# A change to a kernel

A Trainium2 kernel in raw Bass. Each change is traced through the code before it is run; then its result is given, and at the end why.

## The inputs

From the reference program:

~~~python
kernel_name = 'mk_seq_postln_d1_jaxref_r8_20f42c'
_drawn_inputs = setup_inputs
def setup_inputs(seed: int=0):
    np.random.seed(seed)
    _w = jnp.asarray
    def _L0_attn_setup():
        import jax, jax.numpy as jnp
        import numpy as np
        import math
        B, T, E = (1, 256, 128)
        H = 16
        D = E // H
        L = 64
        key = jax.random.key(seed)
        ks = jax.random.split(key, 7)
        s = lambda fan: 1.0 / math.sqrt(fan)
        return {'hidden_states': jax.random.normal(ks[0], (B, T, E), dtype=jnp.float32), 'Wq': jax.random.normal(ks[1], (E, E), dtype=jnp.float32) * s(E), 'Wk_down': jax.random.normal(ks[2], (L, E), dtype=jnp.float32) * s(E), 'Wv_down': jax.random.normal(ks[3], (L, E), dtype=jnp.float32) * s(E), 'q_to_latent': jax.random.normal(ks[4], (H, D, L), dtype=jnp.float32) * s(D), 'v_up': jax.random.normal(ks[5], (H, L, D), dtype=jnp.float32) * s(L), 'Wout': jax.random.normal(ks[6], (E, E), dtype=jnp.float32) * s(E)}
    _L0_attn_in = _L0_attn_setup()
    def _L0_ffn_setup():
        import jax, jax.numpy as jnp
        import numpy as np
        FP8_MAX = 448.0
        SCALE = 1.0
        _FP8_DTYPE = getattr(jnp, 'float8_e4m3fn', jnp.float16)
        def quantize_e4m3(t, scale):
            return jnp.clip(t / scale, -FP8_MAX, FP8_MAX).astype(_FP8_DTYPE)
        key = jax.random.key(seed)
        kx, kw = jax.random.split(key)
        B, N, C, F = (8, 512, 128, 128)
        x = jax.random.normal(kx, (B, N, C), dtype=jnp.float32)
        weight = jax.random.normal(kw, (F, C), dtype=jnp.float32) * 0.02
        bias = jnp.zeros((F,), dtype=jnp.float32)
        return {'x': x, 'weight': weight, 'bias': bias}
    _L0_ffn_in = _L0_ffn_setup()
    _d = {'L0_attn_hidden_states': _L0_attn_in['hidden_states'], 'L0_attn_Wq': _L0_attn_in['Wq'], 'L0_attn_Wk_down': _L0_attn_in['Wk_down'], 'L0_attn_Wv_down': _L0_attn_in['Wv_down'], 'L0_attn_q_to_latent': _L0_attn_in['q_to_latent'], 'L0_attn_v_up': _L0_attn_in['v_up'], 'L0_attn_Wout': _L0_attn_in['Wout'], 'L0_ffn_weight': _L0_ffn_in['weight'], 'L0_ffn_bias': _L0_ffn_in['bias']}
    _x0 = _d['L0_attn_hidden_states']
    _d['L0_attn_hidden_states'] = jax.random.normal(jax.random.fold_in(jax.random.key(seed), 1), (1, 2048, 128), dtype=_x0.dtype)
    del _x0
    return _d
def setup_inputs(seed=0):
    import zlib
    import numpy as np
    out = dict(_drawn_inputs(seed))
    spreads = {'L0_ffn_bias': (0.0, 0.1)}
    factors = {}
    for name, (base, spread) in spreads.items():
        noise = np.random.default_rng([zlib.crc32(name.encode()), seed]).standard_normal(out[name].shape)
        drawn = base * np.exp(spread * noise) if base else spread * noise
        out[name] = jnp.asarray(drawn.astype(out[name].dtype))
    for name, factor in factors.items():
        out[name] = (out[name] * factor).astype(out[name].dtype)
    return out
~~~

## The kernel

This version passes the check below.

~~~python
import concourse.bass as bass
from concourse import mybir
from contextlib import ExitStack
def postln_block_kernel(nc, x, xT, wqT, wk_down, wv_down, q2lT, v_upT, woutT, ffn_wT, ffn_bias, out):
    f32, bf16, f16 = mybir.dt.float32, mybir.dt.bfloat16, mybir.dt.float16
    fp8 = mybir.dt.float8e4
    ALU, ACT, AX = mybir.AluOpType, mybir.ActivationFunctionType, mybir.AxisListType
    T, E = x.shape
    L = wk_down.shape[0]
    H = 16
    D = E // H
    BT = 128
    NB = T // BT
    CW = 512
    NC = T // CW
    BC = CW // BT
    PARTS = 3
    ROWS = PARTS * PARTS * D
    PAD = 96
    AUG = 128
    VW = 32
    SCALE = 1.0 / 8.0
    EPS = 1e-5
    assert L == 64 and ROWS == 72
    S_TILES = [(i, c, min(CW, (i + 1) * BT - c * CW)) for i in range(NB) for c in range(i // BC + 1)]
    NS = len(S_TILES)
    GROUPS = [[j] for j in range(2 * BC)] + [[8, 9], [10, 11], [12, 13, 14, 15]]
    NG = len(GROUPS)
    def tiles_of(js):
        out = []
        for n, j in enumerate(js):
            c0 = j // BC
            for c in range(c0, NC):
                o = (j - BC * c0) * BT if c == c0 else 0
                out.append((j, c, o, (n * (NC - c0) + c - c0) * CW))
        return out
    TILES = [tiles_of(js) for js in GROUPS]
    FIRST = [sum(len(t) for t in TILES[:n]) for n in range(NG + 1)]
    NT = FIRST[NG]
    UNROLL = 3
    S_RING, T_RING, P_RING = 3, 3, 3
    EARLY = 20
    assert NS == NT and H % UNROLL == 1 and sorted(sum(GROUPS, [])) == list(range(NB))
    with ExitStack() as ctx:
        def sb(name, shape, dt=f32):
            return ctx.enter_context(nc.sbuf_tensor(name, shape, dt))
        def sem(name):
            return ctx.enter_context(nc.semaphore(name))
        x_sb = sb("x_sb", [BT, NB, E])
        xT_sb = sb("xT_sb", [E, T])
        wqT_sb = sb("wqT_sb", [E, E])
        wk_sb = sb("wk_sb", [L, E])
        wv_sb = sb("wv_sb", [L, E])
        q2l_sb = sb("q2l_sb", [L, E])
        vup_sb = sb("vup_sb", [L, E])
        wout_sb = sb("wout_sb", [E, E])
        wf_sb = sb("wf_sb", [E, E])
        bias_sb = sb("bias_sb", [BT, E])
        wkh_sb = sb("wkh_sb", [E, E])
        wvh_sb = sb("wvh_sb", [E, E])
        full = sb("full", [E, 2, CW])
        rest = sb("rest", [E, 2, CW])
        q_parts = sb("q_parts", [E, PARTS, T], bf16)
        k_parts = sb("k_parts", [E, PARTS, T], bf16)
        q_aug = sb("q_aug", [AUG, UNROLL, T], bf16)
        k_aug = sb("k_aug", [AUG, UNROLL, T], bf16)
        v_all = sb("v_all", [BT, NB, E])
        v_head = sb("v_head", [BT, UNROLL, NB, VW])
        probs = sb("probs", [BT, P_RING, T])
        ctx_sb = sb("ctx_sb", [BT, CW])
        heads = sb("heads", [BT, NB, E])
        tile_max = sb("tile_max", [BT, UNROLL, NB, BC])
        neg_max = sb("neg_max", [BT, NB])
        max_rest = sb("max_rest", [BT, NB])
        max_parts = sb("max_parts", [BT, PARTS, NB], bf16)
        max_rows = sb("max_rows", [PARTS * NB, BT], bf16)
        recip = sb("recip", [BT, NB])
        sel = sb("sel", [BT, BC, D + 1])
        ident_f = sb("ident_f", [BT, BT])
        ident_b = sb("ident_b", [BT, BT], bf16)
        mask = sb("mask", [BT, BT], bf16)
        w8 = sb("w8", [E, 2, E], fp8)
        w_t = sb("w_t", [E, 4, E])
        w_q = sb("w_q", [E, E], bf16)
        heads_t = sb("heads_t", [E, 2, CW])
        z = sb("z", [BT, NB, E])
        y = sb("y", [BT, NB, E])
        y8 = sb("y8", [BT, NB, E], fp8)
        y_b = sb("y_b", [BT, NB, E], bf16)
        y_t = sb("y_t", [E, 2, CW], bf16)
        f_h = sb("f_h", [BT, NB, E], f16)
        stats = sb("stats", [BT, 2, NB, 6])
        mv = sb("mv", [BT, 2, NB, 2])
        dev = sb("dev", [BT, 2, NB])
        rstd = sb("rstd", [BT, 2, NB])
        eps = sb("eps", [BT, 1])
        s_bank = [ctx.enter_context(nc.psum_tensor(f"s_bank{n}", [BT, CW], f32)) for n in range(S_RING)]
        t_bank = [ctx.enter_context(nc.psum_tensor(f"t_bank{n}", [BT, CW], f32)) for n in range(T_RING)]
        o_bank = ctx.enter_context(nc.psum_tensor("o_bank", [BT, CW], f32))
        misc = ctx.enter_context(nc.psum_tensor("misc", [BT, CW], f32))
        turned = misc[:, 0:NB * (D + 1)].rearrange("p (b d) -> p b d", d=D + 1)
        max_t = misc[0:PARTS * NB, 256:256 + BT // 2].bitcast(bf16)
        q_dram = nc.dram_tensor("q_parts_dram", [PARTS, E, T], bf16, kind="Internal").ap()
        k_dram = nc.dram_tensor("k_parts_dram", [H, PARTS * D, T], bf16, kind="Internal").ap()
        x_loaded = sem("x_loaded")
        w_loaded = sem("w_loaded")
        tail_loaded = sem("tail_loaded")
        constants = sem("constants")
        folded = sem("folded")
        folded_sb = sem("folded_sb")
        projected = sem("projected")
        evacuated = sem("evacuated")
        part1 = sem("part1")
        rest_done = sem("rest_done")
        part2 = sem("part2")
        part3 = sem("part3")
        parts_stored = sem("parts_stored")
        def head_sems(name):
            return [sem(f"{name}{b}") for b in range(UNROLL)]
        qk_loaded = head_sems("qk_loaded")
        max_loaded = head_sems("max_loaded")
        s_ready = head_sems("s_ready")
        s_reduced = head_sems("s_reduced")
        max_ready = head_sems("max_ready")
        max_split = head_sems("max_split")
        max_turned = head_sems("max_turned")
        max_copied = head_sems("max_copied")
        t_ready = head_sems("t_ready")
        t_exped = head_sems("t_exped")
        masked = head_sems("masked")
        v_ready = head_sems("v_ready")
        p_used = head_sems("p_used")
        o_copied = head_sems("o_copied")
        ctx_turned = head_sems("ctx_turned")
        normalised = head_sems("normalised")
        cleared = head_sems("cleared")
        HEAD_SEMS = [cleared, qk_loaded, max_loaded, s_ready, s_reduced, max_ready, max_split, max_turned, max_copied,
                     t_ready, t_exped, masked, v_ready, p_used, o_copied, ctx_turned, normalised]
        recip_ready = sem("recip_ready")
        t_h = sem("t_h")
        t_hsb = sem("t_hsb")
        t_attn = sem("t_attn")
        t_z = sem("t_z")
        t_stat = sem("t_stat")
        t_mv = sem("t_mv")
        t_dev = sem("t_dev")
        t_rstd = sem("t_rstd")
        t_y = sem("t_y")
        t_y8 = sem("t_y8")
        t_yb = sem("t_yb")
        t_yt = sem("t_yt")
        t_ytsb = sem("t_ytsb")
        t_f = sem("t_f")
        t_fh = sem("t_fh")
        t_w = sem("t_w")
        t_y8b = sem("t_y8b")
        stored = sem("stored")
        CONSTANTS = 11
        LOOPS = (H - 2) // UNROLL
        QK_LOADS, MAX_LOADS = 16 * 2 * PARTS, 16
        SPLIT_AFTER, TURN_MAX_AFTER = 7, 9
        block = ctx.enter_context(nc.Block())
        banks = s_bank + t_bank + [o_bank]
        @block.sync
        def _(sp):
            sp.dma_start(xT_sb[:], xT).then_inc(x_loaded, 16)
            sp.dma_start(wqT_sb[:], wqT).then_inc(w_loaded, 16)
            sp.dma_start(wk_sb[:], wk_down).then_inc(w_loaded, 16)
            sp.dma_start(wv_sb[:], wv_down).then_inc(w_loaded, 16)
            sp.dma_start(q2l_sb[:], q2lT).then_inc(w_loaded, 16)
            sp.dma_start(vup_sb[:], v_upT).then_inc(w_loaded, 16)
            for c in range(NC):
                cs = slice(c * CW, (c + 1) * CW)
                sp.wait_ge(part3, 2 * c + 1)
                sp.dma_start(q_dram[:, :, cs].rearrange("p e t -> e p t"),
                             q_parts[:, :, cs]).then_inc(parts_stored, 16)
                sp.wait_ge(part3, 2 * c + 2)
                for p in range(PARTS):
                    sp.dma_start(k_dram[:, p * D:(p + 1) * D, cs], k_parts[:, p, cs]).then_inc(parts_stored, 16)
            sp.wait_ge(parts_stored, 16 * 4 * NC)
            def load_head(h, b):
                for i in range(PARTS):
                    r = i * PARTS * D
                    sp.dma_start(k_aug[r:r + PARTS * D, b, :], k_dram[h, :, :]).then_inc(qk_loaded[b], 16)
                    q_rows = q_dram[i, bass.ds(h * D, D), :].rearrange("(o d) t -> o d t", o=1)
                    sp.dma_start(q_aug[r:r + PARTS * D, b, :],
                                 q_rows.broadcast_to([PARTS, D, T])).then_inc(qk_loaded[b], 16)
            def load_max(b):
                sp.wait_ge(max_copied[b], 1)
                sp.dma_start(q_aug[PAD:PAD + PARTS, b, :], max_rows[:]).then_inc(max_loaded[b], 16)
            sp.wait_ge(constants, CONSTANTS)
            load_head(0, 0)
            load_head(1, 1)
            load_max(0)
            def step(h, b, more):
                nxt, old = (b + 1) % UNROLL, (b + 2) % UNROLL
                if more:
                    sp.wait_ge(t_exped[b], FIRST[2] + 1)
                    sp.wait_ge(p_used[b], 2)
                    sp.wait_ge(v_ready[nxt], 1)
                    for sems in HEAD_SEMS:
                        sp.sem_clear(sems[old])
                    sp.sem_inc(cleared[b], 1)
                    load_head(h + 2, old)
                load_max(nxt)
            with sp.Fori(0, (H - 1) // UNROLL - 1) as it:
                for k in range(UNROLL):
                    step(it * UNROLL + k, k, True)
            for h in range(H - 1 - UNROLL, H - 1):
                step(h, h % UNROLL, h + 2 < H)
            sp.wait_ge(stored, 16 * NC)
        @block.gpsimd
        def _(pool):
            pool.dma_start(x_sb[:], x.rearrange("(b p) e -> p b e", p=BT)).then_inc(tail_loaded, 16)
            pool.dma_start(wout_sb[:], woutT).then_inc(tail_loaded, 16)
            pool.dma_start(wf_sb[:], ffn_wT).then_inc(tail_loaded, 16)
            pool.dma_start(bias_sb[:], ffn_bias.rearrange("(o e) -> o e", o=1).broadcast_to([BT, E])).then_inc(tail_loaded, 16)
            pool.memset(ident_f[:], 0.0).then_inc(constants, 1)
            pool.wait_ge(constants, 1)
            pool.affine_select(out=ident_f[:], in_=ident_f[:], compare_op=ALU.not_equal, fill=1.0,
                               base=0, pattern=[[-1, BT]], channel_multiplier=1).then_inc(constants, 1)
            pool.wait_ge(constants, 2)
            pool.tensor_copy(ident_b[:], ident_f[:]).then_inc(constants, 1)
            pool.wait_ge(constants, 3)
            pool.memset(mask[:], 0.0).then_inc(constants, 1)
            pool.wait_ge(constants, 4)
            pool.affine_select(out=mask[:], in_=mask[:], compare_op=ALU.is_ge, fill=-1e30,
                               base=0, pattern=[[-1, BT]], channel_multiplier=1).then_inc(constants, 1)
            pool.wait_ge(constants, 5)
            pool.memset(q_aug[64:128, :, :], 0.0).then_inc(constants, 1)
            pool.wait_ge(constants, 6)
            pool.memset(k_aug[64:128, :, :], 0.0).then_inc(constants, 1)
            pool.wait_ge(constants, 7)
            pool.memset(k_aug[PAD:128, :, :], 1.0).then_inc(constants, 1)
            pool.wait_ge(constants, 8)
            pool.memset(v_head[:], 0.0).then_inc(constants, 1)
            pool.wait_ge(constants, 9)
            pool.memset(v_head[:, :, :, D:D + 1], 1.0).then_inc(constants, 1)
            pool.wait_ge(constants, 10)
            pool.memset(eps[:], EPS).then_inc(constants, 1)
            pool.wait_ge(constants, 11)
            def copy_values(h, b):
                pool.tensor_copy(v_head[:, b, :, 0:D], v_all[:, :, bass.ds(h * D, D)]).then_inc(v_ready[b], 1)
            def split_max(b, first=False):
                done = max_split[b]
                pool.wait_ge(max_ready[b], 1)
                if not first:
                    pool.wait_ge(max_turned[(b + 2) % UNROLL], 1)
                pool.tensor_copy(max_parts[:, 0, :], neg_max[:]).then_inc(done, 1)
                pool.wait_ge(done, 1)
                pool.tensor_tensor(max_rest[:], neg_max[:], max_parts[:, 0, :], ALU.subtract).then_inc(done, 1)
                pool.wait_ge(done, 2)
                pool.tensor_copy(max_parts[:, 1, :], max_rest[:]).then_inc(done, 1)
                pool.wait_ge(done, 3)
                pool.tensor_tensor(max_parts[:, 2, :], max_rest[:], max_parts[:, 1, :], ALU.subtract).then_inc(done, 1)
            def mask_group(b, n):
                for k, (j, c, o, col) in enumerate(TILES[n]):
                    if c == j // BC:
                        pool.wait_ge(t_exped[b], FIRST[n] + k + 1)
                        d = probs[:, (b * NG + n) % P_RING, col + o:col + o + BT]
                        pool.affine_select(out=d, in_=d, compare_op=ALU.is_ge, fill=0.0, base=0,
                                           pattern=[[1, BT]], channel_multiplier=-1).then_inc(masked[b], 1)
            split_max(0, first=True)
            pool.wait_ge(evacuated, 2 * NC + NC)
            copy_values(0, 0)
            mask_group(0, 0)
            mask_group(0, 1)
            def step(h, b, more):
                nxt, old = (b + 1) % UNROLL, (b + 2) % UNROLL
                if more:
                    pool.wait_ge(p_used[old], NG)
                    copy_values(h + 1, nxt)
                for n in range(2, NG):
                    mask_group(b, n)
                    if more and n == SPLIT_AFTER:
                        split_max(nxt)
                if more:
                    mask_group(nxt, 0)
                    mask_group(nxt, 1)
            with pool.Fori(0, (H - 1) // UNROLL) as it:
                for k in range(UNROLL):
                    step(it * UNROLL + k, k, True)
            step(H - 1, (H - 1) % UNROLL, False)
        @block.scalar
        def _(act):
            for n in range(2 * NC):
                c, is_k = n // 2, n % 2
                parts, scale = (k_parts, 1.0) if is_k else (q_parts, SCALE)
                act.wait_ge(projected, n + 1)
                if n >= 2:
                    act.wait_ge(part3, n - 1)
                act.activation(full[:, n % 2, :], banks[n % 7][:], ACT.Copy, scale=scale).then_inc(part1, 1)
                act.activation(parts[:, 0, c * CW:(c + 1) * CW], banks[n % 7][:], ACT.Copy,
                               scale=scale).then_inc(evacuated, 1)
            for n in range(2 * NC, 3 * NC):
                act.wait_ge(projected, n + 1)
                c = n - 2 * NC
                act.activation(v_all[:, c * BC:(c + 1) * BC, :].rearrange("p b e -> p (b e)"),
                               banks[n % 7][:], ACT.Copy).then_inc(evacuated, 1)
            def exp_group(b, n, first=False):
                if n >= P_RING:
                    act.wait_ge(p_used[b], n - P_RING + 1)
                elif not first:
                    act.wait_ge(p_used[(b + 2) % UNROLL], NG + n - P_RING + 1)
                for k, (j, c, o, col) in enumerate(TILES[n]):
                    u = FIRST[n] + k
                    act.wait_ge(t_ready[b], u + 1)
                    act.activation(probs[:, (b * NG + n) % P_RING, col + o:col + CW],
                                   t_bank[(b * NT + u) % T_RING][:, o:CW], ACT.Exp).then_inc(t_exped[b], 1)
            def copy_sums(b):
                act.wait_ge(p_used[b], NG)
                act.activation(ctx_sb[:], o_bank[:], ACT.Copy).then_inc(o_copied[b], 1)
            exp_group(0, 0, first=True)
            exp_group(0, 1, first=True)
            def step(b, more, first=False):
                nxt = (b + 1) % UNROLL
                for n in range(2, NG):
                    exp_group(b, n)
                if more:
                    exp_group(nxt, 0)
                copy_sums(b)
                if more:
                    exp_group(nxt, 1)
            with act.Fori(0, (H - 1) // UNROLL) as it:
                for k in range(UNROLL):
                    step(k, True)
            step((H - 1) % UNROLL, False)
            for g in range(NC):
                act.wait_ge(t_h, g + 1)
                if g >= 2:
                    act.wait_ge(t_attn, g - 1)
                act.activation(heads_t[:, g % 2, :], s_bank[g % 2][:], ACT.Copy).then_inc(t_hsb, 1)
            for g in range(NC):
                act.wait_ge(t_mv, g + 1)
                act.activation(dev[:, 0, g * BC:(g + 1) * BC], mv[:, 0, g * BC:(g + 1) * BC, 1], ACT.Sqrt,
                               bias=eps[:]).then_inc(t_dev, 1)
            for g in range(NC):
                act.wait_ge(t_yt, g + 1)
                if g >= 2:
                    act.wait_ge(t_f, g - 1)
                act.activation(y_t[:, g % 2, :], s_bank[g % 2][:, 0:CW // 2].bitcast(bf16), ACT.Copy).then_inc(t_ytsb, 1)
                act.wait_ge(t_f, g + 1)
                act.activation(f_h[:, g * BC:(g + 1) * BC, :].rearrange("p b e -> p (b e)"),
                               t_bank[g % 2][:], ACT.Copy).then_inc(t_fh, 1)
            for g in range(NC):
                act.wait_ge(t_mv, NC + g + 1)
                act.activation(dev[:, 1, g * BC:(g + 1) * BC], mv[:, 1, g * BC:(g + 1) * BC, 1], ACT.Sqrt,
                               bias=eps[:]).then_inc(t_dev, 1)
            for g in range(NC):
                act.wait_ge(t_y, NC + g + 1)
                act.dma_start(out[g * CW:(g + 1) * CW, :].rearrange("(b p) e -> p b e", p=BT),
                              z[:, g * BC:(g + 1) * BC, :]).then_inc(stored, 16)
        @block.tensor
        def _(pe):
            pe.wait_ge(w_loaded, 16 * 5)
            pe.matmul(misc[:, 0:E], wk_sb[:], q2l_sb[:], start=True, stop=True)
            pe.matmul(misc[:, E:2 * E], wv_sb[:], vup_sb[:], start=True, stop=True).then_inc(folded, 1)
            pe.wait_ge(x_loaded, 16)
            for n in range(3 * NC):
                if n == 1:
                    pe.wait_ge(folded_sb, 1)
                if n >= 7:
                    pe.wait_ge(evacuated, n - 6)
                if n < 2 * NC:
                    c = n // 2
                    w = wkh_sb if n % 2 else wqT_sb
                    mm = pe.matmul(banks[n % 7][:], w[:], xT_sb[:, c * CW:(c + 1) * CW], start=True, stop=True)
                else:
                    c = n - 2 * NC
                    for b in range(BC):
                        t = c * CW + b * BT
                        mm = pe.matmul(banks[n % 7][:, b * BT:(b + 1) * BT], xT_sb[:, t:t + BT], wvh_sb[:],
                                       start=True, stop=True)
                mm.then_inc(projected, 1)
            def max_tile(b, u, first=False):
                i, c, w = S_TILES[u]
                diagonal = c == i // BC
                bank = s_bank[(b * NS + u) % S_RING]
                if u >= S_RING:
                    pe.wait_ge(s_reduced[b], u - S_RING + 1)
                elif not first:
                    pe.wait_ge(s_reduced[(b + 2) % UNROLL], NS + u - S_RING + 1)
                mm = pe.matmul(bank[:, 0:w], q_aug[0:PAD, b, i * BT:(i + 1) * BT],
                               k_aug[0:PAD, b, c * CW:c * CW + w], start=True, stop=not diagonal)
                if diagonal:
                    mm = pe.matmul(bank[:, w - BT:w], ident_b[:], mask[:], start=False, stop=True)
                mm.then_inc(s_ready[b], 1)
            def score_tile(b, n, k, first=False):
                j, c, o, col = TILES[n][k]
                u = FIRST[n] + k
                if u >= T_RING:
                    pe.wait_ge(t_exped[b], u - T_RING + 1)
                elif not first:
                    pe.wait_ge(t_exped[(b + 2) % UNROLL], NT + u - T_RING + 1)
                pe.matmul(t_bank[(b * NT + u) % T_RING][:, o:CW], k_aug[:, b, j * BT:(j + 1) * BT],
                          q_aug[:, b, c * CW + o:(c + 1) * CW], start=True, stop=True).then_inc(t_ready[b], 1)
            def score_group(b, n, max_tiles, first=False):
                for k in range(len(TILES[n])):
                    score_tile(b, n, k, first)
                    if max_tiles:
                        max_tile(*max_tiles.pop(0))
            def value_group(b, n, first=False):
                if n == 0 and not first:
                    pe.wait_ge(o_copied[(b + 2) % UNROLL], 1)
                pe.wait_ge(t_exped[b], FIRST[n + 1])
                for m, j in enumerate(GROUPS[n]):
                    pe.wait_ge(masked[b], j + 1)
                    c0 = j // BC
                    cols = probs[:, (b * NG + n) % P_RING, m * (NC - c0) * CW:(m + 1) * (NC - c0) * CW]
                    cols = cols.rearrange("p (c q t) -> p c q t", q=BC, t=BT)
                    sums = o_bank[:].rearrange("p (c t) -> p c t", t=BT)
                    for q in range(BC):
                        lo = c0 if BC * c0 + q >= j else c0 + 1
                        if lo < NC:
                            mm = pe.matmul(sums[q * VW:(q + 1) * VW, lo:NC, :], v_head[:, b, j, :],
                                           cols[:, lo - c0:, q, :], start=j == 0, stop=LAST_KEYS[q, lo] == j)
                mm.then_inc(p_used[b], 1)
            LAST_KEYS = {(q, NC - 1): BC * (NC - 1) + q for q in range(BC)}
            LAST_KEYS.update({(q, c): None for q in range(BC) for c in range(NC - 1)})
            def turn_sums(b):
                pe.wait_ge(o_copied[b], 1)
                for c in range(NC):
                    mm = pe.matmul(turned[:, c * BC:(c + 1) * BC, :].rearrange("p b d -> p (b d)"),
                                   ctx_sb[:, c * BT:(c + 1) * BT], sel[:].rearrange("p b d -> p (b d)"),
                                   start=True, stop=True)
                mm.then_inc(ctx_turned[b], 1)
            def turn_max(b):
                pe.wait_ge(max_split[b], 4)
                pe.transpose(max_t, max_parts[:].rearrange("p a b -> p (a b)"), ident_b[:]).then_inc(max_turned[b], 1)
            pe.wait_ge(evacuated, 3 * NC)
            pe.wait_ge(qk_loaded[0], QK_LOADS)
            for u in range(NS):
                max_tile(0, u, first=True)
            pe.wait_ge(qk_loaded[1], QK_LOADS)
            early = [(1, u) for u in range(EARLY)]
            for _ in range(6):
                max_tile(*early.pop(0))
            turn_max(0)
            while len(early) > 8:
                max_tile(*early.pop(0))
            pe.wait_ge(max_loaded[0], MAX_LOADS)
            score_group(0, 0, early, first=True)
            score_group(0, 1, early, first=True)
            def step(b, more, more2, first=False):
                nxt, old = (b + 1) % UNROLL, (b + 2) % UNROLL
                tiles = [(nxt, u) for u in range(EARLY, NS)] if more else []
                tiles += [(old, u) for u in range(EARLY)] if more2 else []
                pe.wait_ge(v_ready[b], 1)
                for n in range(NG):
                    if n == 1:
                        pe.wait_ge(normalised[old], 1)
                    value_group(b, n)
                    if n + 2 < NG:
                        if n + 2 == SPLIT_AFTER and more2:
                            pe.wait_ge(cleared[b], 1)
                        if n + 2 == SPLIT_AFTER + 1 and more2:
                            pe.wait_ge(qk_loaded[old], QK_LOADS)
                        score_group(b, n + 2, tiles)
                        if n + 2 == TURN_MAX_AFTER and more:
                            turn_max(nxt)
                    elif more:
                        if n + 2 == NG:
                            pe.wait_ge(max_loaded[nxt], MAX_LOADS)
                        score_group(nxt, n + 2 - NG, tiles)
                assert not tiles
                if more:
                    pe.wait_ge(max_copied[nxt], 1)
                turn_sums(b)
            with pe.Fori(0, LOOPS) as it:
                for k in range(UNROLL):
                    step(k, True, True)
            for h in range(LOOPS * UNROLL, H):
                step(h % UNROLL, h + 1 < H, h + 2 < H)
            for g in range(NC):
                pe.wait_ge(normalised[(H - 1) % UNROLL], 1)
                if g >= 2:
                    pe.wait_ge(t_hsb, g - 1)
                for b in range(BC):
                    mm = pe.transpose(s_bank[g % 2][:, b * BT:(b + 1) * BT], heads[:, g * BC + b, :], ident_f[:])
                mm.then_inc(t_h, 1)
                pe.wait_ge(t_hsb, g + 1)
                if g >= 2:
                    pe.wait_ge(t_z, g - 1)
                if g == 0:
                    pe.wait_ge(tail_loaded, 64)
                for b in range(BC):
                    mm = pe.matmul(t_bank[g % 2][:, b * BT:(b + 1) * BT], heads_t[:, g % 2, b * BT:(b + 1) * BT],
                                   wout_sb[:], start=True, stop=True)
                mm.then_inc(t_attn, 1)
            pe.wait_ge(t_w, 11)
            for g in range(NC):
                pe.wait_ge(t_yb, g + 1)
                if g >= 2:
                    pe.wait_ge(t_ytsb, g - 1)
                for b in range(BC):
                    mm = pe.transpose(s_bank[g % 2][:, b * BT // 2:(b + 1) * BT // 2].bitcast(bf16),
                                      y_b[:, g * BC + b, :], ident_b[:])
                mm.then_inc(t_yt, 1)
                pe.wait_ge(t_ytsb, g + 1)
                if g < 2:
                    pe.wait_ge(t_z, NC)
                else:
                    pe.wait_ge(t_fh, g - 1)
                for b in range(BC):
                    mm = pe.matmul(t_bank[g % 2][:, b * BT:(b + 1) * BT], y_t[:, g % 2, b * BT:(b + 1) * BT],
                                   w_q[:], start=True, stop=True)
                mm.then_inc(t_f, 1)
        @block.vector
        def _(dve):
            last = UNROLL - 1
            dve.memset(tile_max[:], -3.0e38).then_inc(p_used[last], NG)
            dve.memset(rstd[:, 0, :], 0.0).then_inc(o_copied[last], 1)
            dve.memset(recip[:], 0.0).then_inc(normalised[last], 1)
            dve.wait_ge(constants, 2)
            dve.tensor_copy(sel[:], ident_f[:].rearrange("p (q r) -> p q r", q=BC)[:, :, 0:D + 1]).then_inc(t_w, 1)
            dve.wait_ge(folded, 1)
            dve.tensor_copy(wkh_sb[:], misc[:, 0:E]).then_inc(t_w, 1)
            dve.wait_ge(t_w, 2)
            dve.tensor_copy(wvh_sb[:], misc[:, E:2 * E]).then_inc(folded_sb, 1)
            for n in range(2 * NC):
                c = n // 2
                parts = k_parts if n % 2 else q_parts
                cs = slice(c * CW, (c + 1) * CW)
                dve.wait_ge(evacuated, n + 1)
                dve.tensor_tensor(rest[:, n % 2, :], full[:, n % 2, :], parts[:, 0, cs],
                                  ALU.subtract).then_inc(rest_done, 1)
                dve.wait_ge(rest_done, n + 1)
                dve.tensor_copy(parts[:, 1, cs], rest[:, n % 2, :]).then_inc(part2, 1)
                dve.wait_ge(part2, n + 1)
                dve.tensor_tensor(parts[:, 2, cs], rest[:, n % 2, :], parts[:, 1, cs],
                                  ALU.subtract).then_inc(part3, 1)
            def reduce_tile(b, u):
                i, c, w = S_TILES[u]
                dve.wait_ge(s_ready[b], u + 1)
                dve.tensor_reduce(tile_max[:, b, i, c:c + 1], s_bank[(b * NS + u) % S_RING][:, 0:w], AX.X,
                                  ALU.max).then_inc(s_reduced[b], 1)
            def negate_max(b):
                dve.wait_ge(s_reduced[b], NS)
                dve.tensor_reduce(neg_max[:], tile_max[:, b], AX.X, ALU.max, negate=True).then_inc(max_ready[b], 1)
            def copy_max(b, first=False):
                if not first:
                    dve.wait_ge(max_loaded[(b + 2) % UNROLL], MAX_LOADS)
                dve.wait_ge(max_turned[b], 1)
                dve.tensor_copy(max_rows[:], max_t).then_inc(max_copied[b], 1)
            def normalise(h, b):
                dve.wait_ge(ctx_turned[b], 1)
                dve.reciprocal(recip[:], turned[:, :, D]).then_inc(recip_ready, 1)
                dve.wait_ge(recip_ready, 1)
                dve.sem_clear(recip_ready)
                dve.tensor_tensor(heads[:, :, bass.ds(h * D, D)], turned[:, :, 0:D],
                                  recip[:].rearrange("p (b o) -> p b o", o=1).broadcast_to([BT, NB, D]),
                                  ALU.mult).then_inc(normalised[b], 1)
            COPY_AT = 5
            for u in range(NS):
                reduce_tile(0, u)
            negate_max(0)
            for u in range(EARLY):
                if u == COPY_AT:
                    copy_max(0, first=True)
                reduce_tile(1, u)
            def step(h, b, more, more2):
                nxt, old = (b + 1) % UNROLL, (b + 2) % UNROLL
                if more:
                    for u in range(EARLY, NS):
                        reduce_tile(nxt, u)
                    negate_max(nxt)
                if more2:
                    for u in range(COPY_AT):
                        reduce_tile(old, u)
                if more:
                    copy_max(nxt)
                if more2:
                    for u in range(COPY_AT, EARLY):
                        reduce_tile(old, u)
                normalise(h, b)
            with dve.Fori(0, LOOPS) as it:
                for k in range(UNROLL):
                    step(it * UNROLL + k, k, True, True)
            for h in range(LOOPS * UNROLL, H):
                step(h, h % UNROLL, h + 1 < H, h + 2 < H)
            t_done = [2]
            def w_step(ins):
                ins.then_inc(t_w, 1)
                t_done[0] += 1
                dve.wait_ge(t_w, t_done[0])
            dve.wait_ge(tail_loaded, 64)
            w_step(dve.tensor_scalar(w_t[:, 0, :], wf_sb[:], 448.0, -448.0, ALU.min, ALU.max))
            w_step(dve.tensor_scalar(w_t[:, 1, :], wf_sb[:], 240.0, -240.0, ALU.min, ALU.max))
            w_step(dve.tensor_scalar(w8[:, 0, :], w_t[:, 1, :], 1.0, None, ALU.mult, saturate=False))
            w_step(dve.tensor_scalar(w8[:, 1, :], w_t[:, 0, :], 0.5, None, ALU.mult, saturate=False))
            w_step(dve.tensor_tensor(w_t[:, 2, :], w_t[:, 0, :], w_t[:, 0, :], ALU.mult))
            w_step(dve.tensor_scalar(w_t[:, 2, :], w_t[:, 2, :], 128.0 ** 2, None, ALU.is_ge))
            w_step(dve.scalar_tensor_tensor(out=w_t[:, 3, :], in0=w8[:, 1, :], scalar=2.0, in1=w8[:, 0, :],
                                            op0=ALU.mult, op1=ALU.subtract))
            w_step(dve.tensor_tensor(w_t[:, 1, :], w_t[:, 3, :], w_t[:, 2, :], ALU.mult))
            dve.tensor_tensor(w_q[:], w_t[:, 1, :], w8[:, 0, :], ALU.add).then_inc(t_w, 1)
            def layernorm(which, g, src, dst):
                base = which * NB + g * BC
                for b in range(g * BC, (g + 1) * BC):
                    dve.bn_stats(stats[:, which, b, :], src[:, b, :]).then_inc(t_stat, 1)
                for b in range(g * BC, (g + 1) * BC):
                    dve.wait_ge(t_stat, which * NB + b + 1)
                    ins = dve.bn_aggr(mv[:, which, b, :], stats[:, which, b, :])
                ins.then_inc(t_mv, 1)
            def normal(which, g, src, dst):
                gs = slice(g * BC, (g + 1) * BC)
                dve.wait_ge(t_dev, which * NC + g + 1)
                dve.reciprocal(rstd[:, which, gs], dev[:, which, gs]).then_inc(t_rstd, 1)
                dve.wait_ge(t_rstd, which * NC + g + 1)
                dve.wait_ge(t_mv, which * NC + g + 1)
                for b in range(g * BC, (g + 1) * BC):
                    ins = dve.tensor_scalar(dst[:, b, :], src[:, b, :], mv[:, which, b, 0:1], rstd[:, which, b:b + 1],
                                            ALU.subtract, ALU.mult)
                ins.then_inc(t_y, 1)
            for g in range(NC):
                gs = slice(g * BC, (g + 1) * BC)
                dve.wait_ge(t_attn, g + 1)
                dve.tensor_tensor(z[:, gs, :].rearrange("p b e -> p (b e)"), t_bank[g % 2][:],
                                  x_sb[:, gs, :].rearrange("p b e -> p (b e)"), ALU.add).then_inc(t_z, 1)
                dve.wait_ge(t_z, g + 1)
                layernorm(0, g, z, y)
            for g in range(NC):
                gs = slice(g * BC, (g + 1) * BC)
                normal(0, g, z, y)
                dve.wait_ge(t_y, g + 1)
                dve.tensor_copy(y8[:, gs, :], y[:, gs, :], saturate=False).then_inc(t_y8, 1)
                dve.wait_ge(t_y8, g + 1)
                dve.tensor_copy(y_b[:, gs, :], y8[:, gs, :]).then_inc(t_yb, 1)
                for b in range(g * BC, (g + 1) * BC):
                    ins = dve.tensor_tensor(y[:, b, :], y[:, b, :], bias_sb[:], ALU.add)
                ins.then_inc(t_y8b, 1)
            for g in range(NC):
                gs = slice(g * BC, (g + 1) * BC)
                dve.wait_ge(t_fh, g + 1)
                dve.wait_ge(t_y8b, g + 1)
                dve.tensor_tensor(y[:, gs, :], y[:, gs, :], f_h[:, gs, :], ALU.add).then_inc(t_z, 1)
                dve.wait_ge(t_z, NC + g + 1)
                layernorm(1, g, y, z)
            for g in range(NC):
                normal(1, g, y, z)
_INS = ["x", "xT", "wqT", "wk_down", "wv_down", "q2lT", "v_upT", "woutT", "ffn_wT", "ffn_bias"]
def kernel(L0_attn_hidden_states, L0_attn_Wq, L0_attn_Wk_down, L0_attn_Wv_down, L0_attn_q_to_latent,
           L0_attn_v_up, L0_attn_Wout, L0_ffn_weight, L0_ffn_bias):
    import numpy as np
    import concourse.bacc as bacc
    from concourse import mybir as _mybir
    from concourse.bass_utils import run_bass_kernel_spmd
    x = np.asarray(L0_attn_hidden_states)[0]
    T, E = x.shape
    H, D, L = L0_attn_q_to_latent.shape
    laid = {
        "x": x,
        "xT": x.T,
        "wqT": np.asarray(L0_attn_Wq).T,
        "wk_down": np.asarray(L0_attn_Wk_down),
        "wv_down": np.asarray(L0_attn_Wv_down),
        "q2lT": np.asarray(L0_attn_q_to_latent).reshape(H * D, L).T,
        "v_upT": np.asarray(L0_attn_v_up).transpose(1, 0, 2).reshape(L, H * D),
        "woutT": np.asarray(L0_attn_Wout).T,
        "ffn_wT": np.asarray(L0_ffn_weight).T,
        "ffn_bias": np.asarray(L0_ffn_bias),
    }
    nc = bacc.Bacc("TRN2", target_bir_lowering=False, num_devices=1)
    arrays, args = {}, []
    for name in _INS:
        a = np.ascontiguousarray(laid[name])
        arrays[f"in_{name}"] = a
        args.append(nc.dram_tensor(f"in_{name}", a.shape, _mybir.dt.from_np(a.dtype), kind="ExternalInput").ap())
    out = nc.dram_tensor("out", (T, E), _mybir.dt.from_np(x.dtype), kind="ExternalOutput").ap()
    postln_block_kernel(nc, *args, out)
    r = run_bass_kernel_spmd(nc, [arrays], core_ids=[0])
    return r.results[0]["out"].reshape(1, T, E)
~~~

## The check

Each version is built for the chip and then run in the instruction-level simulator with its race detector on. The run must end, and the outputs must be finite and agree with the reference within bounds. A version can fail by a data race, a semaphore race, a deadlock, NaN or inf, wrong values, a read of memory that it has not written, or a refusal by the build. The simulator fills memory that was never written with NaN and refuses most reads of bytes that still belong to an earlier tile. The race detector takes semaphore waits and drains, with what follows from them, as order. Queue order serves between TensorE's matmuls and transposes, except in the row-tile case below; on another engine it does not order a compute instruction's write after an earlier compute instruction's read, whatever the distance. It also counts as data races, when nothing orders them, two engines on one PSUM bank and 32-partition quadrant, reads included; two matmuls from different row tiles of one tiling mode into one bank and quadrant; and two Pool instructions in which different Q7 cores both read or both write the same 16 partitions, the cores being counted from each operand's start partition. A wait on an engine's compute instruction covers its earlier compute instructions. Most reads of SBUF or PSUM bytes last written under another tensor's name are refused, padding included.

## Change 1, to the kernel above

~~~diff
--- before.py
+++ after.py
@@ -24,6 +24,7 @@
     assert L == 64 and ROWS == 72
     S_TILES = [(i, c, min(CW, (i + 1) * BT - c * CW)) for i in range(NB) for c in range(i // BC + 1)]
     NS = len(S_TILES)
+    DIAGONALS = [u for u, (i, c, w) in enumerate(S_TILES) if c == i // BC]
     GROUPS = [[j] for j in range(2 * BC)] + [[8, 9], [10, 11], [12, 13, 14, 15]]
     NG = len(GROUPS)
     def tiles_of(js):
@@ -78,7 +79,8 @@
         sel = sb("sel", [BT, BC, D + 1])
         ident_f = sb("ident_f", [BT, BT])
         ident_b = sb("ident_b", [BT, BT], bf16)
-        mask = sb("mask", [BT, BT], bf16)
+        mask = sb("mask", [BT, CW])
+        masked_scores = sb("masked_scores", [BT, BC, CW])
         w8 = sb("w8", [E, 2, E], fp8)
         w_t = sb("w_t", [E, 4, E])
         w_q = sb("w_q", [E, E], bf16)
@@ -224,7 +226,7 @@
             pool.wait_ge(constants, 3)
             pool.memset(mask[:], 0.0).then_inc(constants, 1)
             pool.wait_ge(constants, 4)
-            pool.affine_select(out=mask[:], in_=mask[:], compare_op=ALU.is_ge, fill=-1e30,
+            pool.affine_select(out=mask[:, CW - BT:], in_=mask[:, CW - BT:], compare_op=ALU.is_ge, fill=-1e30,
                                base=0, pattern=[[-1, BT]], channel_multiplier=1).then_inc(constants, 1)
             pool.wait_ge(constants, 5)
             pool.memset(q_aug[64:128, :, :], 0.0).then_inc(constants, 1)
@@ -374,17 +376,13 @@
                 mm.then_inc(projected, 1)
             def max_tile(b, u, first=False):
                 i, c, w = S_TILES[u]
-                diagonal = c == i // BC
                 bank = s_bank[(b * NS + u) % S_RING]
                 if u >= S_RING:
                     pe.wait_ge(s_reduced[b], u - S_RING + 1)
                 elif not first:
                     pe.wait_ge(s_reduced[(b + 2) % UNROLL], NS + u - S_RING + 1)
-                mm = pe.matmul(bank[:, 0:w], q_aug[0:PAD, b, i * BT:(i + 1) * BT],
-                               k_aug[0:PAD, b, c * CW:c * CW + w], start=True, stop=not diagonal)
-                if diagonal:
-                    mm = pe.matmul(bank[:, w - BT:w], ident_b[:], mask[:], start=False, stop=True)
-                mm.then_inc(s_ready[b], 1)
+                pe.matmul(bank[:, 0:w], q_aug[0:PAD, b, i * BT:(i + 1) * BT],
+                          k_aug[0:PAD, b, c * CW:c * CW + w], start=True, stop=True).then_inc(s_ready[b], 1)
             def score_tile(b, n, k, first=False):
                 j, c, o, col = TILES[n][k]
                 u = FIRST[n] + k
@@ -532,8 +530,15 @@
             def reduce_tile(b, u):
                 i, c, w = S_TILES[u]
                 dve.wait_ge(s_ready[b], u + 1)
-                dve.tensor_reduce(tile_max[:, b, i, c:c + 1], s_bank[(b * NS + u) % S_RING][:, 0:w], AX.X,
-                                  ALU.max).then_inc(s_reduced[b], 1)
+                scores, top = s_bank[(b * NS + u) % S_RING][:, 0:w], tile_max[:, b, i, c:c + 1]
+                if c == i // BC:
+                    if i >= BC:
+                        dve.wait_ge(s_reduced[b], DIAGONALS[i - BC] + 1)
+                    ins = dve.tensor_tensor_reduce(masked_scores[:, i % BC, 0:w], scores, mask[:, CW - w:], 1.0, -3.0e38,
+                                                   ALU.add, ALU.max, top)
+                else:
+                    ins = dve.tensor_reduce(top, scores, AX.X, ALU.max)
+                ins.then_inc(s_reduced[b], 1)
             def negate_max(b):
                 dve.wait_ge(s_reduced[b], NS)
                 dve.tensor_reduce(neg_max[:], tile_max[:, b], AX.X, ALU.max, negate=True).then_inc(max_ready[b], 1)
~~~

### Trace

1. Hunks in order.
 - `DIAGONALS`: a Python list of tile indices with `c == i // BC`.
 - `mask` grows from bf16 [128,128] to f32 [128,512]; new SBUF tensor `masked_scores` f32 [128,4,512].
 - Pool `affine_select` now works on `mask[:, CW - BT:]`, columns 384 to 511.
 - `max_tile`: the identity-times-mask matmul goes; one matmul per tile, `stop=True`, incrementing `s_ready[b]`.
 - `reduce_tile`: diagonal tiles use `tensor_tensor_reduce` (scores from `s_bank`, mask from SBUF, out to `masked_scores`, accumulator to `tile_max`), with a new wait on `s_reduced[b]` when `i >= 4`. Other tiles keep `tensor_reduce`.

2. `S_TILES` by hand: rows i=0..3 have one tile each (u=0..3), i=4..7 two (u=4..11), i=8..11 three (u=12..23), i=12..15 four (u=24..39). NS=40. So `DIAGONALS` = 0,1,2,3,5,7,9,11,14,17,20,23,27,31,35,39. It has 16 entries, one per i, so `DIAGONALS[i - BC]` is the tile of row i-4. For i=15 it is entry 11, value 23. No index is out of range.

3. SBUF space. Bytes per partition, in declaration order: through `k_aug` 78848; `v_all` and `v_head` bring 93184; `probs` 117760; `ctx_sb` and `heads` 128000; the small max tensors, `recip`, `sel` and both identities 130224; the new `mask` 132272; `masked_scores` 140464; the fp8 weights, `w_t`, `w_q`, `heads_t` 147120; `z` and `y` 163504; the rest about 177076. The Trainium skill's SBUF page gives about 208 KiB usable, 212992 bytes. It fits with over 35000 to spare.

4. Mask contents. `pool.memset(mask[:], 0.0)` fills all 512 columns, then `pool.wait_ge(constants, 4)` orders the `affine_select`. Its pattern `[[-1, BT]]` with `channel_multiplier=1` keeps p - t >= 0 and fills -1e30 elsewhere, on 128 columns, matching out and in_. The count on `constants` is unchanged at 11. A diagonal tile has w = (i % 4 + 1)*128; `mask[:, CW - w:]` has w columns, zeros followed by the triangle in the last 128. For i=0, w=128: only the triangle. For i=5, w=256: 128 zeros then the triangle. For i=15, w=512: the whole buffer. This lands where the old matmul wrote, `bank[:, w - BT:w]`.

5. Is the mask written before the DVE reads it? The DVE itself waits only `constants` >= 2. Its first use follows `dve.wait_ge(s_ready[b], u + 1)`. That increment comes from a PE matmul after `pe.wait_ge(qk_loaded[0], QK_LOADS)`, whose DMAs SP issues after `sp.wait_ge(constants, CONSTANTS)`, value 11. Pool waits for each constant before the next one. The chain orders the read after both Pool writes.

6. Operand legality. The PSUM page allows a VectorE instruction one tensor input from PSUM; `scores` is the only one, with `mask` in SBUF. All operands are f32 and start at partition 0, so no differing quadrants arise. `masked_scores[:, i % BC, 0:w]`, `scores` and `mask[:, CW - w:]` all have shape [128,w]; `top` is [128,1]. The arguments read as scale 1.0, seed -3.0e38, add, then max, accumulator `top`. The Trainium skill does not give the builder's argument order for this call; the order used is consistent with that reading, and two operations plus an accumulator are in the form of a DVE instruction. That remains a residual risk.

7. Write after write on `masked_scores` within a head. Slot i % 4 is reused every four rows. For i=4 (u=5) the wait is `s_reduced[b]` >= 1; row 0's u=0 supplies it. For i=10 (u=20) it is >= 10; u=9 supplies the tenth. For i=15 (u=39) it is >= 24; u=23 supplies that. Every producer is earlier on the same DVE queue, so no wait can block for ever, and the count is reached only once that tile has completed.

8. The same slots across heads: i<4 takes no wait. Can head 1's u=0 overlap head 0's u=27 in slot 0? Between them stands `negate_max(0)` with `dve.wait_ge(s_reduced[b], NS)`, 40. In a middle `step`, the tiles `EARLY..39` of `nxt` are followed by `negate_max(nxt)`, again waiting 40, before `reduce_tile(old, 0)`. Heads never interleave their reduces otherwise: tiles 0..19 of one head end a step and 20..39 of that same head open the next. The reuse is ordered in all trips, the unrolled last ones included.

9. The new wait and the clears. SP clears `s_reduced[old]` after `p_used[b]` >= 2. The PE's value group 1 of that step waits `normalised[old]`, which the DVE increments after all waits of the old head. So the old waits precede the clear. Could a new-generation wait see the old value 40? The PE's score groups 2 to 6 hold 4+4+3+3+3=17 tiles, hence pop 17 maxima of `nxt`; `pe.wait_ge(cleared[b], 1)` precedes group 7. The last three maxima of `nxt` therefore follow the clear, and the DVE must see all 40 reductions before touching `old`. Its new waits come after the clear. Only the DVE increments this semaphore.

10. `tile_max` readiness. The DVE page says that an accumulator output is a second instruction, and warns that queue drain alone does not make a same-engine read safe. `negate_max` waits 40 increments of `s_reduced`, with the new instruction carrying one like the old. The initial memset of `tile_max` is earlier than the completed `t_w` waits, so the write after it is ordered. In a later head with the same b, the earlier `negate_max` read is ordered through `max_ready`, Pool's split, `max_turned` and `copy_max`'s wait.

11. PSUM. With the second matmul gone, the group is one instruction with `start=True, stop=True`, overwriting `bank[:, 0:w]`; nothing accumulates on stale bits. The PE reuses a bank only after `s_reduced` covers tile u-3: u=3 waits 1, u=39 waits 37, and u=0 of the next head waits 38 of the previous. The scores of the new instruction are read before its increment, so no bank is shared in time. `ident_b` is still produced and used by `turn_max`.

12. Values. Score plus -1e30 in fp32 gives about -1e30, below any real score, and the diagonal itself is kept, so every row has a finite maximum. The seed -3.0e38 is finite and loses to all of them. Unused `tile_max` entries stay -3.0e38. `masked_scores` is never read, so no stale byte enters.

13. Weighing. No ordering or count fault was found. The riskiest access is the unread scratch `masked_scores` rewritten across heads without its own wait for i<4; `dve.wait_ge(s_reduced[b], NS)` in `negate_max` closes it. The remaining doubt is the builder's acceptance of the fused instruction. The forecast is a pass.

Verdict before the run: it passes the check (chance of passing: 85 in 100).

### Result

The version passed the check.

## Why change 1 passed

A near version failed with a data race:

~~~text
RaceCondition: Single-core race (core 0)
WRITE(masked_scores) without proper synchronization with prior op WRITE(masked_scores) which is DVE instruction #31, but this WRITE is only synchronized with DVE instructions through #30.
[cut]
~~~

From that version to this one:

~~~diff
--- before.py
+++ after.py
@@ -25,4 +25,5 @@
     S_TILES = [(i, c, min(CW, (i + 1) * BT - c * CW)) for i in range(NB) for c in range(i // BC + 1)]
     NS = len(S_TILES)
+    DIAGONALS = [u for u, (i, c, w) in enumerate(S_TILES) if c == i // BC]
     GROUPS = [[j] for j in range(2 * BC)] + [[8, 9], [10, 11], [12, 13, 14, 15]]
     NG = len(GROUPS)
@@ -80,5 +81,5 @@
         ident_b = sb("ident_b", [BT, BT], bf16)
         mask = sb("mask", [BT, CW])
-        masked_scores = sb("masked_scores", [BT, CW])
+        masked_scores = sb("masked_scores", [BT, BC, CW])
         w8 = sb("w8", [E, 2, E], fp8)
         w_t = sb("w_t", [E, 4, E])
@@ -532,5 +533,7 @@
                 scores, top = s_bank[(b * NS + u) % S_RING][:, 0:w], tile_max[:, b, i, c:c + 1]
                 if c == i // BC:
-                    ins = dve.tensor_tensor_reduce(masked_scores[:, 0:w], scores, mask[:, CW - w:], 1.0, -3.0e38,
+                    if i >= BC:
+                        dve.wait_ge(s_reduced[b], DIAGONALS[i - BC] + 1)
+                    ins = dve.tensor_tensor_reduce(masked_scores[:, i % BC, 0:w], scores, mask[:, CW - w:], 1.0, -3.0e38,
                                                    ALU.add, ALU.max, top)
                 else:
~~~

The easiest thing to break was the scratch output that nobody reads. `tensor_tensor_reduce` must still write its elementwise result, here the masked scores, and successive diagonals can be in flight on the DVE with nothing ordering their writes.

In the near version every diagonal wrote `masked_scores[:, 0:w]`, starting at the same column. The message reports a write to `masked_scores` against DVE instruction #31, ordered only through #30. The pair is likely rows 0 and 1, tiles 0 and 1. `s_ready[b]` orders the DVE after the PE, and `pe.wait_ge(s_reduced[b], u - S_RING + 1)` carries that back only to tile u-3. Diagonals in rows 0 to 3 are one tile apart, and those in rows 4 to 7 are two apart.

The passing version writes `masked_scores[:, i % BC, 0:w]`, so a slot returns after four rows. `dve.wait_ge(s_reduced[b], DIAGONALS[i - BC] + 1)` names the earlier writer. That writer is at least five tiles back, so the `s_bank` handshake already implies the order; the four slots likely suffice without the wait (not run). Across heads, `negate_max` waits for all 40 reductions.

The rule comes from the message and the check: queue order alone does not order two DVE writes.

The trace in hindsight. The forecast was right. Steps 7 and 8 decided it: slot reuse within a head is ordered by the new wait, and across heads by the wait for 40 in `negate_max`.



The recount agrees: 16 diagonals, waits of 1, 10 and 24 for rows 4, 10 and 15, 17 score tiles in groups 2 to 6, and 177076 bytes per partition. The trace did not note that the three-bank handshake already gives the same order as the new wait.

Step 6 rested on a guess about the argument order of `tensor_tensor_reduce`. The pass settles that doubt for the build and simulator; it shows nothing about the chip.

To carry over. When a fused DVE reduction gains an output that nothing reads, check that output for write-after-write order between successive instructions: find how far back the existing semaphore waits reach, and compare that distance with the reuse distance of the scratch slots.
